# A change to a kernel

A Trainium2 kernel in raw Bass. Each change is traced through the code before it is run; then its result is given, and at the end why.

## The inputs

From the reference program:

~~~python
kernel_name = 'mk_gnn_resnorm_d4_gnn_r32_3a6d0f'
~~~

The reference program's inputs, by name, type and shape:

~~~text
x: float32 [10000, 512]
src: int32 [5000]
dst: int32 [5000]
edge_type_2: int32 [5000]
edge_weight: float32 [5000]
L0_gnn_W1: float32 [512, 256]
L0_gnn_b1: float32 [256]
L0_gnn_W2: float32 [256, 512]
L0_gnn_b2: float32 [512]
L1_gnn_basis1: float32 [30, 512, 512]
L1_gnn_att1: float32 [2, 30]
L1_gnn_gate_w1: float32 [2, 512, 1]
L1_gnn_root1: float32 [512, 512]
L1_gnn_bias1: float32 [512]
L1_gnn_basis2: float32 [30, 512, 512]
L1_gnn_att2: float32 [2, 30]
L1_gnn_gate_w2: float32 [2, 512, 1]
L1_gnn_root2: float32 [512, 512]
L1_gnn_bias2: float32 [512]
L2_gnn_W_qkv: float32 [1536, 512]
L2_gnn_b_qkv: float32 [1536]
L2_gnn_W_ff: float32 [512, 512]
L2_gnn_b_ff: float32 [512]
L3_gnn_W_l: float32 [512, 512]
L3_gnn_W_r: float32 [512, 512]
L3_gnn_b: float32 [512]
~~~

## The kernel

This version passes the check below. Parts that the changes do not touch are left out, as marked.

~~~python
import concourse.bass as bass
from concourse import mybir
from contextlib import ExitStack
F32, F32R, BF16, I32 = mybir.dt.float32, mybir.dt.float32r, mybir.dt.bfloat16, mybir.dt.int32
ALU, ACT, AX = mybir.AluOpType, mybir.ActivationFunctionType, mybir.AxisListType
N, EDGES, DM, DH = 10000, 5000, 512, 256
HEADS, DK = 8, 64
RELATIONS, BASES = 2, 30
NODE_COLS = -(-N // 128)
NODE_SPAN = NODE_COLS * 128
NODE_STEPS = NODE_COLS
ET, EP = 40, 125
D_TILES = -(-EDGES // 128)
# ... lines 14 to 16 left out
def prepare(nc, persist, src, dst, edge_type, edge_weight):
    P = persist
# ... lines 19 to 22 left out
    with ctx:
        def sb(name, shape, dt=F32):
            return ctx.enter_context(nc.sbuf_tensor(name, shape, dt))
        def sem(name):
            return ctx.enter_context(nc.semaphore(name))
        raw_i = sb("raw_i", [ET, 3, EP], I32)
        raw_f = sb("raw_f", [ET, 4, EP])
        edge = sb("edge", [EP, 4, ET])
# ... lines 31 to 56 left out
        table = {d: sb(f"table_{d}", [128, tag[d].cols]) for d in "DS"}
# ... lines 58 to 101 left out
        def _(dve):
# ... lines 103 to 164 left out
            link(nc.vector.tensor_copy(start["D"][:, :], ps_tot["D"][:, 0:NODE_COLS]))
# ... lines 166 to 177 left out
            def advance(d, t, first):
                cols = tag[d].cols
                if first:
                    nc.vector.tensor_copy(table[d][:, :], start[d][:, :]).then_inc(table_step[d], 1)
# ... lines 182 to 185 left out
            def halve(d, t, first):
# ... lines 187 to 189 left out
                nc.vector.tensor_copy(table_hi[d][:, :], table[d][:, :]).then_inc(table_step[d], 1)
# ... lines 191 to 214 left out
            dve.wait_ge(lookup_read["D"], ET)
            dve.wait_ge(lookup_read["S"], ET)
            for d in "DS":
# ... lines 218 to 230 left out
                link(nc.vector.tensor_scalar(value[:, 0, :], edge[:, 0 if d == "D" else 1, :], 1.0, None, ALU.add))
                link(nc.vector.tensor_scalar(value[:, 1, :], edge[:, 3 if d == "D" else 0, :], 1.0, None, ALU.add))
# ... lines 233 to 241 left out
                dve.wait_ge(pe_steps, 6 if d == "D" else 7)
# ... lines 243 to 270 left out
            link(nc.vector.tensor_scalar(mask[:, 0:NODE_COLS], total["D"][:, :], 1.0, None, ALU.max))
# ... lines 272 to 276 left out
            link(nc.vector.tensor_copy(idsT["D"][0:40, :], ps_tot["S"][0:40, 128:256]))
            mark["transposed"] = link(nc.vector.tensor_copy(idsT["S"][:, :], ps_tot["S"][0:41, 256:384]))
            dve.wait_ge(reloaded, 80)
            for n, out in enumerate((P.last_D, P.last_S0, P.last_S1, P.dinv, P.rdeg)):
# ... lines 281 to 301 left out
        def _(pe):
# ... lines 303 to 317 left out
            for d in "DS":
# ... lines 319 to 322 left out
                if d == "D":
# ... lines 324 to 346 left out
            for d in "DS":
                pe.wait_ge(dve_steps, mark["ordering operands " + d])
                if d == "S":
                    pe.wait_ge(dve_steps, mark["sorted D"])
# ... lines 351 to 361 left out
            def weigh(t, begin, end):
                for m in range(3):
                    last = nc.tensor.matmul(ps_edge[:, 0:NODE_COLS], oh_lo["D"][:, bass.ds(t, 1), :].rearrange("p a c -> p (a c)"),
# ... lines 365 to 372 left out
            for n in range(5):
                out = ps_tot["D"][0:NODE_COLS, n * 128:(n + 1) * 128] if n < 4 else ps_tot["S"][0:NODE_COLS, 0:128]
                nc.tensor.transpose(out, node_f[:, n, :], P.ident[:, :])
            nc.tensor.transpose(ps_tot["S"][0:40, 128:256], sorted_f["D"][:, 0, 0:40], P.ident[:, :])
            nc.tensor.transpose(ps_tot["S"][0:41, 256:384], sorted_f["S"][:, 0, 0:41], P.ident[:, :]).then_inc(pe_steps, 1)
        @block.sync
        def _(sp):
# ... lines 380 to 382 left out
            for a, out in ((dst, key_bc["D"]), (src, key_bc["S"]), (edge_type, low_bc)):
# ... lines 384 to 392 left out
            for n in range(5):
                sp.dma_start(col0[:, n:n + 1], pos_dram[n][N - 128:N].rearrange("(p a) -> p a", a=1)).then_inc(reloaded, 16)
# ... lines 395 to 397 left out
def combine_bases(nc, mixed_w, all_att, all_basis):
    QUARTERS = 4
# ... lines 400 to 405 left out
    with ctx:
# ... lines 407 to 431 left out
        def _(act):
            for l in range(2):
                for q in range(QUADS):
                    for c in range(4):
# ... lines 436 to 439 left out
                        nc.scalar.activation(mixed[:, (l * QUADS + q) % 2, 2 * c, :], ps[:, 2 * c % 4, :], ACT.Copy)\
# ... lines 441 to 450 left out
        def _(pe):
            pe.wait_ge(att_loaded, 2 * QUARTERS * RELATIONS * 16)
            for l in range(2):
                for q in range(QUADS):
                    for c in range(4):
                        g = 4 * (l * QUADS + q) + c
                        pe.wait_ge(bases_loaded[c], 16 * (l * QUADS + q + 1))
                        for h in range(GROUPS):
                            if g >= 2:
                                pe.wait_ge(copied_act if h == 0 else copied_dve, g - 1)
                            for j in range(4):
                                col = (4 * h + j) * 512
                                last = nc.tensor.matmul(ps[32 * j:32 * j + 32, (2 * c + h) % 4, :], att[l][:, :],
                                                        bases[:, c, col:col + 512], start=True, stop=True)
                            last.then_inc(mixed_done, 1)
        @block.sync
        def _(sp):
            sp.wait_ge(att_zeroed, 2)
            with nc.allow_non_contiguous_dma(reason="60 coefficients"):
                for l in range(2):
                    for s in range(QUARTERS):
                        for r in range(RELATIONS):
                            col = QUARTERS * r + s
                            sp.dma_start(att[l][s:K:QUARTERS, col:col + 1],
# ... lines 475 to 485 left out
class Ordering:
    def __init__(self, tiles, cols, gather, same_run):
        self.tiles, self.cols, self.gather, self.same_run = tiles, cols, gather, same_run
class Step:
# ... lines 490 to 499 left out
    def back(self, k):
        return Step(self.c - k, self.i)
def pipelined(eng, n, *stages):
    lag = max(l for l, _ in stages)
    head = lag + 4 + (n - lag) % 4
    for j in range(head):
        for l, stage in stages:
            if j >= l:
                stage(Step(j - l))
    with eng.Fori(0, (n - head) // 4) as i:
        for s in range(4):
            for l, stage in stages:
                stage(Step(head + s - l, i))
    for j in range(n, n + lag):
        for l, stage in stages:
            if j - l < n:
                stage(Step(j - l))
PASSES = {"N1": NODE_STEPS, "E1": D_TILES, "N2": NODE_STEPS, "E2": D_TILES, "N3": NODE_STEPS,
          "E3": S_TILES, "N4": NODE_STEPS, "E4": S_TILES, "N5": NODE_STEPS, "E5": D_TILES,
          "E6": D_TILES, "N6": NODE_STEPS, "E7": D_TILES, "N7": NODE_STEPS}
DENSE = ("N1", "N3", "E3", "N4", "E4", "N5", "E5", "E6", "E7", "N7")
TRANSPOSED = ("N1", "E1", "E2", "N3", "E3", "N4", "E4", "N5", "E5", "E6", "E7", "N7")
SCANNED = ("E1", "E2", "E3", "E4", "E6", "E7")
# ... lines 523 to 528 stand in the diff
    def __init__(self, sem, passes, credit=0):
        self.sem, self.credit, self.first, self.last, at = sem, credit, {}, {}, 0
        for p, n in PASSES.items():
            self.first[p] = at
            at += n if p in passes else 0
            self.last[p] = at
    def done(self, p, step):
        return self.sem, step.number(self.credit + self.first[p] + 1)
    def free(self, p, step, depth):
        return self.sem, step.number(self.credit + self.first[p] + 1 - depth)
    def through(self, p):
        return self.sem, self.credit + self.last[p]
class Ring:
    def __init__(self, sems, passes, credit=0):
        self.sems, self.credit, self.first, at = sems, credit, {}, 0
        for p, n in PASSES.items():
# ... lines 545 to 547 left out
    def slot(self, p, step):
        return (self.first[p] + step.c) % 4
    def sem(self, p, step):
        return self.sems[self.slot(p, step)]
    def done(self, p, step):
        return self.sem(p, step), step.quarter(self.first[p])
    def free(self, p, step):
        return self.sem(p, step), step.quarter(self.first[p])
    def through(self, p):
        n = self.first[p] + (PASSES[p] if p in self.passes else 0)
        return [(self.sems[s], self.credit + 16 * len(range(s, n, 4))) for s in range(4)]
def layers_block(nc, P, x, out, par, drams):
    X = drams
    ctx = ExitStack()
    with ctx:
        def sb(name, shape, dt=F32):
            return ctx.enter_context(nc.sbuf_tensor(name, shape, dt))
        def sem(name):
            return ctx.enter_context(nc.semaphore(name))
        rows = sb("rows", [128, 5, 4, DM])
        xin, agg, agg2, res, outs = (rows[:, n, :, :] for n in range(5))
# ... lines 569 to 575 left out
        b1 = sb("b1", [128, DH])
        b2, bias1, bias2, bff, b3 = (sb(n, [128, DM]) for n in ("b2", "bias1", "bias2", "bff", "b3"))
        bqkv = sb("bqkv", [128, 3, DM])
        gate = sb("gate", [128, RELATIONS, DM])
        prod = sb("prod", [128, DM])
        srow = sb("srow", [HEADS, D_TILES * 128])
        scores = sb("scores", [128, 2, HEADS])
        att = sb("att", [HEADS, 2, 128])
        list_col = [sb(f"list_col{n}", [128, 4], I32) for n in range(2)]
        z = sb("z", [128, 4])
        g = sb("g", [128, 4])
        sq = sb("sq", [128, 4])
        rn = sb("rn", [128, 4])
# ... lines 589 to 594 stand in the diff
        pT = ctx.enter_context(nc.psum_tensor("pT", [128, 2, DM], F32))
        pM = ctx.enter_context(nc.psum_tensor("pM", [128, 6, DM], F32))
        loaded = Ring([sem(f"loaded{s}") for s in range(4)], LOADED)
        gathered = Ring([sem(f"gathered{s}") for s in range(4)], GATHERED)
        agg_in = Ring([sem(f"agg_in{s}") for s in range(4)], GATHERS + ("E5",))
# ... lines 600 to 609 stand in the diff
        scanned = Tally(sem("scanned"), SCANNED)
        scaled = Tally(sem("scaled"), ("E1", "E2", "E3", "E4", "E6"))
        gated = Tally(sem("gated"), ("E3", "E4"))
        sigmoid = Tally(sem("sigmoid"), ("E3", "E4"))
        summed = Tally(sem("summed"), ("N2", "N3", "N6"))
        product = Tally(sem("product"), TRANSPOSED, credit=2)
        evacuated = Tally(sem("evacuated"), [p for p in TRANSPOSED if p != "E5"], credit=2)
        added = Tally(sem("added"), ("N2", "N4", "N5"))
        squared = Tally(sem("squared"), ("N3",))
        bounded = Tally(sem("bounded"), ("N3",))
        inv_norm = Tally(sem("inv_norm"), ("N3",))
        silued = Tally(sem("silued"), ("N7",))
        biased = Tally(sem("biased"), ("N7",))
        y_ready = Tally(sem("y_ready"), ("N3", "N5", "N7"))
        bn_done = Tally(sem("bn_done"), NORMED)
        mean_ready = Tally(sem("mean_ready"), NORMED)
        var_ready = Tally(sem("var_ready"), NORMED)
        rstd_ready = Tally(sem("rstd_ready"), NORMED)
        shift_ready = Tally(sem("shift_ready"), NORMED)
        finished = Tally(sem("finished"), ("N2", "N3", "N4", "N5", "N6", "N7"), credit=4)
        scored = Tally(sem("scored"), ("E5",))
        score_T = Tally(sem("score_T"), ("E5",))
        score_kept = Tally(sem("score_kept"), ("E5",))
        qk_added = Tally(sem("qk_added"), ("E5",))
        v_done = Tally(sem("v_done"), ("E5",))
        v_added = Tally(sem("v_added"), ("E5",))
        multiplied = Tally(sem("multiplied"), ("E5",))
        att_cut = Tally(sem("att_cut"), ("E6",))
        att_T = Tally(sem("att_T"), ("E6",))
# ... lines 639 to 645 stand in the diff
        def wait_all(eng, pairs):
            for pair in pairs:
                wait(eng, pair)
        def xin_in(p):
            return loaded if p in LOADED else gathered
        def settle(eng):
            eng.sem_inc(settled, 1)
        def col(table, step):
            return table[:, bass.ds(step.t, 1)]
        def node_rows(array, step):
            return array[N - 128:N, :] if step.i is None and step.c == 0 else \
# ... lines 657 to 665 left out
        WEIGHTS = [("N1", "n", square(par.W1), DM // 128, DH, None),
                   ("E1", "n", square(par.W2), DH // 128, DM, "N1"),
                   ("E3", 0, relation(0, 0), 4, DM, None), ("E3", 1, relation(0, 1), 4, DM, None),
                   ("E3", "n", square(par.root1), 4, DM, "N3"),
                   ("N4", 0, relation(1, 0), 4, DM, "E3"), ("N4", 1, relation(1, 1), 4, DM, "E3"),
                   ("E4", "n", square(par.root2), 4, DM, "N4"),
                   ("N5", 0, square(par.W_qkv[:, 0:DM]), 4, DM, "E4"),
                   ("N5", 1, square(par.W_qkv[:, DM:2 * DM]), 4, DM, "E4"),
                   ("N5", 2, square(par.W_qkv[:, 2 * DM:]), 4, DM, None),
                   ("E5", "n", square(par.W_ff), 4, DM, "N5"),
                   ("N6", 0, square(par.W_l), 4, DM, "E5"), ("N6", 1, square(par.W_r), 4, DM, "E5")]
# ... lines 677 to 680 left out
        def load_weights(sp, p):
            for n, (_, _, source, k, width, _) in weights_before(p):
                if n:
                    sp.wait_ge(w_low, n)
                sp.dma_start(staged[:, 0:k * width].rearrange("p (k n) -> p k n", k=k), source).then_inc(w_loaded, 16)
        def split_weights_high(act, p):
            for n, (_, place, _, k, width, after) in weights_before(p):
                act.wait_ge(w_loaded, 16 * (n + 1))
                if after:
                    wait(act, product.through(after))
                src = staged[:, 0:k * width].rearrange("p (k n) -> p k n", k=k)
                nc.scalar.activation(halves(place)[0][:, 0:k, 0:width], src, ACT.Copy).then_inc(w_high, 1)
        def split_weights_low(dve, p):
            for n, (_, place, _, k, width, after) in weights_before(p):
                dve.wait_ge(w_high, n + 1)
                src = staged[:, 0:k * width].rearrange("p (k n) -> p k n", k=k)
                hi, lo = halves(place)
                nc.vector.tensor_tensor(lo[:, 0:k, 0:width], src, hi[:, 0:k, 0:width].bitcast(F32), ALU.subtract)\
                    .then_inc(w_low, 1)
        XIN_USED = {"N1": transposed, "E1": scaled, "N2": summed, "E2": scaled, "N3": summed, "E3": scaled,
                    "N4": transposed, "E4": scaled, "N5": transposed, "E5": transposed, "E6": scaled,
                    "N6": summed, "E7": transposed, "N7": transposed}
        PT_USED = {p: scanned if p in SCANNED else split for p in TRANSPOSED}
        AGG_USED = {"N2": summed, "N3": summed, "N4": evacuated, "N5": evacuated, "E5": transposed,
                    "N6": summed, "N7": silued}
        OUT_FILLED = {p: evacuated if p in ("N1", "E1", "E2", "E3", "E4", "E6", "E7") else
                      v_added if p == "E5" else finished for p in PASSES}
        STORES = {"N1": X.h, "E1": X.r1, "N2": X.g, "E2": X.r2, "N3": X.x1, "E3": X.r3, "N4": X.hb, "E4": X.r4,
                  "N5": X.x2, "E5": X.v, "E6": X.r5, "N6": X.x3, "E7": X.r6, "N7": out}
        LOADS = {"N1": x, "N2": X.h, "N3": X.g, "N4": X.x1, "N5": X.hb, "E6": X.v, "N6": X.x2, "N7": X.x3}
        STORE_LAG = {p: {"N5": 8, "N7": 9}.get(p, 7) for p in PASSES}
        WIDTH = {p: DH if p in ("N1", "E1", "N2", "E2") else DM for p in PASSES}
        IN_WIDTH = {p: DH if p in ("E1", "N2", "E2", "N3") else DM for p in PASSES}
        NAMES = list(PASSES)
        def before(p, passes):
            return ([q for q in NAMES[:NAMES.index(p)] if q in passes] or [None])[-1]
        block = ctx.enter_context(nc.Block())
        @block.sync
        def _(sp):
            for n, (a, source) in enumerate((
                    (b1, par.b1), (b2, par.b2), (bias1, par.bias1), (bias2, par.bias2), (bff, par.b_ff), (b3, par.b3))):
                sp.dma_start(a[:, :], source.partition_broadcast(128)).then_inc(consts_loaded, 16)
            sp.dma_start(bqkv[:, :, :].rearrange("p a n -> p (a n)"), par.b_qkv.partition_broadcast(128))\
                .then_inc(consts_loaded, 16)
            for p, n in PASSES.items():
                load_weights(sp, p)
                edge = p[0] == "E"
                if p in ("E3", "E4"):
                    if p == "E4":
                        wait(sp, gated.through("E3"))
                    sp.dma_start(gate[:, :, :].rearrange("p a n -> p (a n)"),
                                 par.gate[p == "E4"].rearrange("r d a -> (r d a)").partition_broadcast(128))\
                        .then_inc(consts_loaded, 16)
                if p in LOADS:
                    q = before(p, PASSES)
                    if q:
                        wait(sp, XIN_USED[q].through(q))
                    if p == "E6":
                        sp.wait_ge(softmax, 8)
                    if p != "N1":
                        maker = {"N2": "N1", "N3": "N2", "N4": "N3", "N5": "N4", "E6": "E5", "N6": "N5", "N7": "N6"}[p]
                        wait_all(sp, stored.through(maker))
                def load(step, p=p, edge=edge):
                    if step.c >= 4:
                        wait(sp, XIN_USED[p].free(p, step, 4))
                    at = (edge_rows if edge else node_rows)(LOADS[p], step)
                    s = loaded.slot(p, step)
                    sp.dma_start(xin[:, s, 0:IN_WIDTH[p]], at).then_inc(loaded.sem(p, step), 16)
                def load_residual(step, p=p):
                    s = res_in.slot(p, step)
                    if step.c >= 4:
                        wait(sp, y_ready.free(p, step, 4))
                    source = {"N3": x, "N5": X.x1, "N7": X.x3}[p]
                    sp.dma_start(res[:, s, :], node_rows(source, step)).then_inc(res_in.sem(p, step), 16)
                def store(step, p=p, edge=edge):
                    wait(sp, OUT_FILLED[p].done(p, step))
                    at = (edge_rows if edge else node_rows)(STORES[p], step)
                    sp.dma_start(at, outs[:, stored.slot(p, step), 0:WIDTH[p]]).then_inc(stored.sem(p, step), 16)
                if p in RESIDUAL:
                    q = before(p, RESIDUAL)
                    if q:
                        wait(sp, y_ready.through(q))
                    pipelined(sp, n, (0, load), (RESIDUAL[p], load_residual), (STORE_LAG[p], store))
                elif p in LOADS:
                    pipelined(sp, n, (0, load), (STORE_LAG[p], store))
                else:
                    pipelined(sp, n, (0, store))
            wait_all(sp, stored.through("N7"))
        @block.gpsimd
        def _(pool):
            pool.sem_inc(product.sem, 2)
            pool.sem_inc(evacuated.sem, 2)
            pool.sem_inc(finished.sem, 4)
            for s in range(4):
# ... lines 775 to 785 stand in the diff
                    bounds_check=source.shape[0] - 1, oob_is_err=False).then_inc(ring.sem(p, step), 16)
            for p, n in PASSES.items():
                src_pass = {"E1": "N1", "N2": "E1", "E2": "N2", "N3": "E2", "E3": "N3", "N4": "E3", "E4": "N4",
                            "N5": "E4", "E5": "N5", "N6": "E6", "E7": "N6", "N7": "E7"}.get(p)
                if not src_pass:
                    continue
                wait_all(pool, stored.through(src_pass))
                source = STORES[src_pass]
                edge = p[0] == "E"
                q = before(p, PASSES)
                if edge:
                    wait(pool, XIN_USED[q].through(q))
                qa = before(p, AGG_USED)
# ... lines 799 to 804 stand in the diff
                            settle(pool)
                        side = P.S if p in ("E3", "E4") else P.D
                        gather(p, step, gathered, xin, IN_WIDTH[p], side.gather, source, list_col[0], list_copied)
# ... lines 808 to 830 stand in the diff
                    settle(pool)
                    nc.gpsimd.tensor_scalar(sq[:, s:s + 1], sq[:, s:s + 1], 1e-24, None, ALU.max).then_inc(bounded.sem, 1)
                    wait(pool, bounded.done(p, step))
                    nc.gpsimd.tensor_tensor(rn[:, s:s + 1], sq[:, s:s + 1], half[:, 0:1], ALU.pow).then_inc(inv_norm.sem, 1)
                def inverse_std(step, p=p):
                    s = step.c % 4
# ... lines 837 to 842 stand in the diff
                    stages += [({"N3": 6, "N5": 5, "N6": 4, "N7": 6}[p], inverse_std)]
                pipelined(pool, n, *stages)
        @block.tensor
        def _(pe):
            def transpose(p, step, tile, width, bank=None, tell=True):
                s = step.c % 2 if bank is None else bank
                for k in range(width // 128):
                    last = nc.tensor.transpose(pT[:, s, k * 128:(k + 1) * 128], tile[:, k * 128:(k + 1) * 128], P.ident[:, :])
                if tell:
                    last.then_inc(transposed.sem, 1)
            def multiply(dst, hi, lo, w_hi, w_lo, k_tiles, width):
                for k in range(k_tiles):
                    at = slice(k * 128, (k + 1) * 128)
                    nc.tensor.matmul(dst[:, 0:width], hi[:, at], w_hi(k), start=k == 0, stop=False)
                    nc.tensor.matmul(dst[:, 0:width], hi[:, at], w_lo(k), start=False, stop=False)
                    last = nc.tensor.matmul(dst[:, 0:width], lo[:, at], w_hi(k), start=False, stop=k == k_tiles - 1)
                return last
            for p, n in PASSES.items():
                if p not in TRANSPOSED:
                    continue
                q = before(p, TRANSPOSED)
                if q:
                    wait(pe, PT_USED[q].through(q))
                    wait(pe, evacuated.through(q))
# ... lines 867 to 869 left out
                def turn(step, p=p):
                    s4, s2 = step.c % 4, step.c % 2
                    if p in ("N1", "N4", "N5", "N7", "E7"):
                        wait(pe, xin_in(p).done(p, step))
                        tile = xin[:, xin_in(p).slot(p, step), :]
                    elif p == "N3":
# ... lines 876 to 882 left out
                    transpose(p, step, tile, DH if p in ("E1", "E2", "N3") else DM)
                def turn_back(step, p=p):
# ... lines 885 to 887 left out
                    for k in range(DH // 128):
# ... lines 889 to 891 left out
                def dense(step, p=p):
# ... lines 893 to 900 left out
                    elif p in ("E7", "N7"):
                        place = 0 if p == "E7" else 1
                        w_hi, w_lo = (lambda k: we_hi[:, place, k, :]), (lambda k: we_lo[:, place, k, :])
                    else:
                        width = DH if p == "N1" else DM
                        w_hi, w_lo = (lambda k: wn_hi[:, k, 0:width]), (lambda k: wn_lo[:, k, 0:width])
                    multiply(pM[:, s2, :], xT_hi[:, s2, :], xT_lo[:, s2, :], w_hi, w_lo,
                             2 if p == "N3" else 4, DH if p == "N1" else DM).then_inc(product.sem, 1)
                def turn_pair(step, p=p):
                    wait(pe, xin_in(p).done(p, step))
                    wait(pe, agg_in.done(p, step))
                    if step.c >= 1:
                        wait(pe, split.free(p, step, 1))
                    transpose(p, step, xin[:, xin_in(p).slot(p, step), :], DM, 0, False)
                    transpose(p, step, agg[:, agg_in.slot(p, step), :], DM, 1)
# ... lines 916 to 934 left out
                def turn_att(step, p=p):
# ... lines 936 to 939 left out
                    settle(pe)
                    nc.tensor.transpose(pM[:, 4 + s2, 0:HEADS], att[:, s2, :], P.ident[0:HEADS, 0:HEADS])\
                        .then_inc(att_T.sem, 1)
                if p in ("E1", "E2"):
                    pipelined(pe, n, (0, turn), (1, turn_back))
                elif p == "E5":
                    pipelined(pe, n, (0, turn_pair), (1, qkv), (2, turn_scores))
                elif p == "E6":
                    pipelined(pe, n, (0, turn_att), (1, turn), (3, dense))
                elif p in ("E3", "E4", "E7"):
                    pipelined(pe, n, (0, turn), (2, dense))
                else:
                    pipelined(pe, n, (0, turn), (1, dense))
# ... lines 953 to 958 stand in the diff
                    wait(act, product.through(before(p, TRANSPOSED)))
                def take_high(step, p=p):
                    s2 = step.c % 2
                    wait(act, scanned.done(p, step) if p in SCANNED else transposed.done(p, step))
                    wait(act, product.free(p, step, 2))
                    width = DH if p == "N3" else DM
                    source = scan[:, s2, 0:width] if p in SCANNED else pT[:, s2, 0:width]
                    nc.scalar.activation(xT_hi[:, s2, 0:width], source, ACT.Copy).then_inc(high.sem, 1)
                def take_high_pair(step, p=p):
                    s2 = step.c % 2
                    wait(act, transposed.done(p, step))
                    wait(act, product.free(p, step, 2))
                    nc.scalar.activation(xT_hi[:, s2, :], pT[:, 0, :], ACT.Copy)
                    nc.scalar.activation(rT_hi[:, s2, :], pT[:, 1, :], ACT.Copy).then_inc(high.sem, 1)
                def h_out(step, p=p):
                    wait(act, product.done(p, step))
                    wait(act, stored.free(p, step))
                    settle(act)
                    nc.scalar.activation(outs[:, stored.slot(p, step), 0:DH], pM[:, step.c % 2, 0:DH], ACT.Copy,
                                         scale=col(P.dinv, step)).then_inc(evacuated.sem, 1)
                def scale_edge(step, p=p):
# ... lines 980 to 983 left out
                    width = IN_WIDTH[p]
# ... lines 985 to 989 left out
                    else:
                        settle(act)
                        scale = col(P.weights, step)
                    nc.scalar.activation(y[:, s, 0:width], xin[:, xin_in(p).slot(p, step), 0:width], ACT.Copy, scale=scale)\
                        .then_inc(scaled.sem, 1)
                def copy_out(step, p=p):
                    wait(act, product.done(p, step))
                    wait(act, stored.free(p, step))
                    nc.scalar.activation(outs[:, stored.slot(p, step), 0:WIDTH[p]], pM[:, step.c % 2, 0:WIDTH[p]], ACT.Copy)\
                        .then_inc(evacuated.sem, 1)
# ... lines 1000 to 1007 stand in the diff
                    nc.scalar.activation(outs[:, stored.slot(p, step), :], y[:, step.c % 4, :], ACT.Relu)\
                        .then_inc(finished.sem, 1)
                def sum_squares(step, p=p):
                    s = step.c % 4
                    wait(act, evacuated.done(p, step))
                    if step.c >= 1:
                        wait(act, squared.free(p, step, 1))
                    nc.scalar.activation(prod[:, :], y[:, s, :], ACT.Square, accum_out=sq[:, s:s + 1])\
                        .then_inc(squared.sem, 1)
                def silu(step, p=p):
# ... lines 1018 to 1020 left out
                    nc.scalar.activation(scan[:, step.c % 2, :], agg[:, agg_in.slot(p, step), :], ACT.Silu).then_inc(silued.sem, 1)
                def norm_out(step, p=p):
                    s = step.c % 4
                    wait(act, shift_ready.done(p, step))
                    wait(act, stored.free(p, step))
                    nc.scalar.activation(outs[:, stored.slot(p, step), :], y[:, s, :], ACT.Identity,
                                         scale=rstd[:, s:s + 1], bias=nb[:, s:s + 1]).then_inc(finished.sem, 1)
                def keep_scores(step, p=p):
                    wait(act, score_T.done(p, step))
                    settle(act)
                    nc.scalar.activation(srow[:, bass.ds(step.number(0, 128), 128)], pM[0:HEADS, 5, 0:128], ACT.Copy,
                                         scale=float(DK) ** -0.5).then_inc(score_kept.sem, 1)
                def cut_att(step, p=p):
                    if step.c >= 2:
                        wait(act, att_T.free(p, step, 2))
# ... lines 1036 to 1056 stand in the diff
                    nc.scalar.activation(srow[:, :], srow[:, :], ACT.Exp).then_inc(exps, 1)
                    act.wait_ge(softmax, 8)
                elif p == "E6":
                    pipelined(act, n, (0, cut_att), (2, take_high))
                elif p == "N6":
                    pipelined(act, n, (6, norm_out), (0, prefill))
                elif p == "E7":
                    pipelined(act, n, (0, take_high), (3, copy_out))
                elif p == "N7":
                    pipelined(act, n, (0, take_high), (3, silu), (7, norm_out))
        @block.vector
        def _(dve):
            dve.wait_ge(consts_loaded, 7 * 16)
            for p, n in PASSES.items():
                split_weights_low(dve, p)
                dp = DM if p not in ("E1", "E2") else DH
                if p in ("E3", "E4"):
                    type0 = dve.value_load(P.type0_tiles[0:1, 0:1], min_val=0, max_val=S_TILES)
                    dve.wait_ge(consts_loaded, (8 if p == "E3" else 9) * 16)
                def take_low(step, p=p):
                    s2 = step.c % 2
                    wait(dve, high.done(p, step))
                    width = DH if p == "N3" else DM
                    source = scan[:, s2, 0:width] if p in SCANNED else pT[:, s2, 0:width]
                    nc.vector.tensor_tensor(xT_lo[:, s2, 0:width], source, xT_hi[:, s2, 0:width].bitcast(F32),
# ... lines 1082 to 1088 left out
                def run_sums(step, p=p, dp=dp):
                    s2 = step.c % 2
                    side = P.S if p in ("E3", "E4") else P.D
# ... lines 1092 to 1094 left out
                    if step.c >= 2:
                        wait(dve, product.free(p, step, 2) if p in ("E1", "E2") else split.free(p, step, 2))
# ... lines 1097 to 1103 left out
                def sum_rows(step, p=p):
                    s = step.c % 4
                    wait(dve, xin_in(p).done(p, step))
                    wait(dve, agg_in.done(p, step))
                    width = DM if p == "N6" else DH
                    if p == "N3":
                        if step.c >= 2:
                            wait(dve, transposed.free(p, step, 2))
                        into = scan[:, step.c % 2, 0:width]
                    else:
                        wait(dve, finished.free(p, step, 4))
                        into = y[:, s, 0:width]
                    nc.vector.tensor_tensor(into, xin[:, xin_in(p).slot(p, step), 0:width],
                                            agg[:, agg_in.slot(p, step), 0:width], ALU.add).then_inc(summed.sem, 1)
                def scale_rows(step, p=p):
                    s = step.c % 4
                    wait(dve, summed.done(p, step))
                    nc.vector.scalar_tensor_tensor(y[:, s, 0:DH], y[:, s, 0:DH], col(P.dinv, step), b1[:, :],
                                                   ALU.mult, ALU.add).then_inc(added.sem, 1)
                def relu_scaled(step, p=p):
                    wait(dve, added.done(p, step))
                    wait(dve, stored.free(p, step))
                    nc.vector.tensor_scalar(outs[:, stored.slot(p, step), 0:DH], y[:, step.c % 4, 0:DH], 0.0,
                                            col(P.dinv, step), ALU.max, ALU.mult).then_inc(finished.sem, 1)
                def gcn_out(step, p=p):
                    wait(dve, product.done(p, step))
                    wait(dve, finished.free(p, step, 4))
                    nc.vector.scalar_tensor_tensor(y[:, step.c % 4, :], pM[:, step.c % 2, :], col(P.dinv, step), b2[:, :],
                                                   ALU.mult, ALU.add).then_inc(evacuated.sem, 1)
                def normalise(step, p=p):
# ... lines 1134 to 1136 left out
                    nc.vector.scalar_tensor_tensor(y[:, s, :], y[:, s, :], rn[:, s:s + 1], res[:, res_in.slot(p, step), :],
                                                   ALU.mult, ALU.add).then_inc(y_ready.sem, 1)
                def statistics(step, p=p):
                    s = step.c % 4
                    wait(dve, (summed if p == "N6" else y_ready).done(p, step))
                    nc.vector.bn_stats(stats[:, s, :], y[:, s, :]).then_inc(bn_done.sem, 1)
                def variance(step, p=p):
                    s = step.c % 4
                    wait(dve, bn_done.done(p, step))
                    settle(dve)
# ... lines 1147 to 1154 left out
                def dot_gate(step, p=p):
# ... lines 1156 to 1162 left out
                    nc.vector.scalar_tensor_tensor(
                        prod[:, :], xin[:, xin_in(p).slot(p, step), :], 1.0,
                        gate[:, bass.ds(kind, 1), :].rearrange("p a n -> p (a n)"),
                        ALU.mult, ALU.mult, accum_out=z[:, s:s + 1]).then_inc(gated.sem, 1)
                def message_out(step, p=p):
                    wait(dve, product.done(p, step))
                    wait(dve, stored.free(p, step))
                    bias = {"E3": bias1, "E4": bias2, "E6": bff}[p]
                    scale = 1.0 if p == "E6" else col(P.is_type0, step)
                    nc.vector.scalar_tensor_tensor(outs[:, stored.slot(p, step), :], bias[:, :], scale, pM[:, step.c % 2, :],
                                                   ALU.mult, ALU.add).then_inc(evacuated.sem, 1)
                def add_first(step, p=p):
                    wait(dve, product.done(p, step))
                    wait(dve, agg_in.done(p, step))
                    wait(dve, finished.free(p, step, 4))
                    nc.vector.tensor_tensor(y[:, step.c % 4, :], pM[:, step.c % 2, :], agg[:, agg_in.slot(p, step), :],
                                            ALU.add).then_inc(evacuated.sem, 1)
                def add_second(step, p=p):
                    s = step.c % 4
                    wait(dve, evacuated.done(p, step))
                    wait(dve, agg2_in.done(p, step))
                    nc.vector.tensor_tensor(y[:, s, :], y[:, s, :], agg2[:, agg2_in.slot(p, step), :], ALU.add)\
                        .then_inc(added.sem, 1)
                def add_residual(step, p=p):
                    s = step.c % 4
                    wait(dve, added.done(p, step))
                    wait(dve, res_in.done(p, step))
                    nc.vector.tensor_tensor(y[:, s, :], y[:, s, :], res[:, res_in.slot(p, step), :], ALU.add)\
                        .then_inc(y_ready.sem, 1)
                def add_values(step, p=p):
                    wait(dve, v_done.done(p, step))
                    wait(dve, stored.free(p, step))
                    nc.vector.tensor_tensor(outs[:, stored.slot(p, step), :], pM[:, 4, :], bqkv[:, 2, :], ALU.add)\
# ... lines 1196 to 1214 left out
                def weigh_values(step, p=p):
# ... lines 1216 to 1220 left out
                    nc.vector.tensor_tensor(
                        y[:, s, :].rearrange("p (h d) -> p h d", h=HEADS),
                        xin[:, xin_in(p).slot(p, step), :].rearrange("p (h d) -> p h d", h=HEADS),
                        pM[:, 4 + step.c % 2, 0:HEADS].unsqueeze(2).broadcast_to([128, HEADS, DK]), ALU.mult)\
                        .then_inc(scaled.sem, 1)
                def sage_sum(step, p=p):
                    wait(dve, product.done(p, step))
                    wait(dve, agg_in.done(p, step))
                    tile = agg[:, agg_in.slot(p, step), :]
                    nc.vector.scalar_tensor_tensor(tile, tile, col(P.rdeg, step), pM[:, step.c % 2, :],
                                                   ALU.mult, ALU.add).then_inc(evacuated.sem, 1)
                def sage_bias(step, p=p):
                    tile = agg[:, agg_in.slot(p, step), :]
                    wait(dve, evacuated.done(p, step))
                    nc.vector.tensor_tensor(tile, tile, b3[:, :], ALU.add).then_inc(biased.sem, 1)
                def sage_residual(step, p=p):
# ... lines 1237 to 1240 left out
                    nc.vector.tensor_tensor(y[:, s, :], scan[:, step.c % 2, :], res[:, res_in.slot(p, step), :], ALU.add)\
                        .then_inc(y_ready.sem, 1)
                def soft_max(dve):
                    E = D_TILES * 128
# ... lines 1245 to 1247 left out
                    same = P.D.same_run[0:HEADS, :]
                    wait(dve, score_kept.through("E5"))
# ... lines 1250 to 1266 left out
                if p == "N1":
                    pipelined(dve, n, (0, take_low))
                elif p in ("E1", "E2"):
                    pipelined(dve, n, (0, run_sums))
                elif p == "N2":
                    pipelined(dve, n, (0, sum_rows), (1, scale_rows), (2, relu_scaled))
                elif p == "N3":
                    pipelined(dve, n, (4, statistics), (0, sum_rows), (4, variance), (1, take_low), (2, gcn_out), (3, normalise),
                              (5, shift))
                elif p in ("E3", "E4"):
                    pipelined(dve, n, (0, dot_gate), (1, run_sums), (2, take_low), (3, message_out))
                elif p == "N4":
                    pipelined(dve, n, (0, take_low), (1, add_first), (2, add_second))
                elif p == "N5":
                    pipelined(dve, n, (3, statistics), (0, take_low), (3, variance), (2, add_second), (4, shift),
                              (1, add_first), (2, add_residual))
                elif p == "E5":
                    pipelined(dve, n, (0, take_low_pair), (1, add_values), (1, add_qk), (1, multiply_qk), (1, score))
                    soft_max(dve)
                elif p == "E6":
                    pipelined(dve, n, (0, weigh_values), (1, run_sums), (2, take_low), (3, message_out))
                elif p == "N6":
                    pipelined(dve, n, (1, statistics), (3, shift), (1, variance), (0, sum_rows))
                elif p == "E7":
                    pipelined(dve, n, (0, run_sums), (1, take_low))
                elif p == "N7":
                    pipelined(dve, n, (5, statistics), (0, take_low), (5, variance), (1, sage_sum), (6, shift),
                              (4, sage_residual), (2, sage_bias))
def gnn_kernel(nc, x, src, dst, edge_type, edge_weight, par, out):
    ctx = ExitStack()
    with ctx:
        def sb(name, shape, dt=F32):
            return ctx.enter_context(nc.sbuf_tensor(name, shape, dt))
        def dram(name, rows, width):
            return nc.dram_tensor("rows_" + name, [rows, width], F32).ap()
        P = Named()
        P.ident = sb("ident", [128, 128])
        P.D = Ordering(D_TILES, NODE_COLS, sb("gather_D", [128, D_TILES], I32),
                       sb("same_run_D", [128, D_TILES * 128 + 1], BF16))
        P.S = Ordering(S_TILES, 2 * NODE_COLS, sb("gather_S", [128, S_TILES], I32),
                       sb("same_run_S", [128, S_TILES * 128 + 1], BF16))
        P.receivers, P.weights = sb("receivers", [128, D_TILES], I32), sb("weights", [128, D_TILES])
        P.type0_tiles, P.is_type0 = sb("type0_tiles", [128, 1], I32), sb("is_type0", [128, S_TILES])
        P.last_D, P.last_S0, P.last_S1 = (sb(n, [128, NODE_STEPS], I32) for n in ("last_D", "last_S0", "last_S1"))
        P.dinv, P.rdeg = sb("dinv", [128, NODE_STEPS]), sb("rdeg", [128, NODE_STEPS])
        X = Named()
# ... lines 1313 to 1342 left out
    par.root1, par.root2, par.bias1, par.bias2 = (aps[f"L1_gnn_{n}"] for n in ("root1", "root2", "bias1", "bias2"))
# ... lines 1344 to 1348 left out
~~~

## The check

Each version is built for the chip and then run in the instruction-level simulator with its race detector on. The run must end, and the outputs must be finite and agree with the reference within bounds. A version can fail by a data race, a semaphore race, a deadlock, NaN or inf, wrong values, a read of memory that it has not written, or a refusal by the build. The simulator fills memory that was never written with NaN and refuses most reads of bytes that still belong to an earlier tile.

## Change 1, to the kernel above

~~~diff
--- before.py
+++ after.py
@@ -523,6 +523,7 @@
 GATHERS = ("N2", "N3", "N4", "N5", "N6", "N7")
 GATHERED = ("E1", "E2", "E3", "E4", "E5", "E7")
 LOADED = tuple(p for p in PASSES if p not in GATHERED)
+LISTED = ("E1", "N2", "E2", "N4", "N5")
 RESIDUAL = {"N3": 0, "N5": 0, "N7": 2}
 NORMED = ("N3", "N5", "N6", "N7")
 class Tally:
@@ -589,6 +590,7 @@
         stats = sb("stats", [128, 4, 6])
         mv = sb("mv", [128, 4, 2])
         ve = sb("ve", [128, 4])
+        zero = sb("zero", [128, 1])
         half = sb("half", [128, 1])
         rstd = sb("rstd", [128, 4])
         nb = sb("nb", [128, 4])
@@ -600,10 +602,12 @@
         agg2_in = Ring([sem(f"agg2_in{s}") for s in range(4)], ("N4", "N5"))
         res_in = Ring([sem(f"res_in{s}") for s in range(4)], RESIDUAL)
         stored = Ring([sem(f"stored{s}") for s in range(4)], PASSES, credit=16)
-        list_copied = Tally(sem("list_copied"), GATHERS + GATHERED)
-        list_copied2 = Tally(sem("list_copied2"), ("N4", "N5", "E5"))
-        prefilled = Tally(sem("prefilled"), GATHERS)
-        prefilled2 = Tally(sem("prefilled2"), ("N4", "N5"))
+        list_copied = Tally(sem("list_copied"), [p for p in GATHERS + GATHERED if p not in LISTED])
+        list_copied2 = Tally(sem("list_copied2"), ("E5",))
+        listed = Tally(sem("listed"), LISTED)
+        listed2 = Tally(sem("listed2"), ("N4", "N5"))
+        prefilled = Tally(sem("prefilled"), ("N3", "N7"))
+        bias_filled = Tally(sem("bias_filled"), ("N6",))
         transposed = Tally(sem("transposed"), TRANSPOSED)
         high = Tally(sem("high"), DENSE)
         split = Tally(sem("split"), DENSE)
@@ -639,7 +643,7 @@
         softmax = sem("softmax")
         exps = sem("exps")
         w_loaded, w_high, w_low = sem("w_loaded"), sem("w_high"), sem("w_low")
-        consts_loaded, half_set = sem("consts_loaded"), sem("half_set")
+        consts_loaded, half_set, zero_set = sem("consts_loaded"), sem("half_set"), sem("zero_set")
         settled = sem("settled")
         def wait(eng, pair):
             eng.wait_ge(pair[0], pair[1])
@@ -775,11 +779,13 @@
                 pool.sem_inc(stored.sems[s], 16)
             nc.gpsimd.memset(half[:, :], -0.5).then_inc(half_set, 1)
             pool.wait_ge(half_set, 1)
+            nc.gpsimd.memset(zero[:, :], 0.0).then_inc(zero_set, 1)
             def gather(p, step, ring, tile, width, table, source, column, copied):
                 s = ring.slot(p, step)
-                nc.gpsimd.tensor_copy(column[:, s:s + 1], col(table, step)).then_inc(copied.sem, 1)
-                wait(pool, copied.done(p, step))
-                settle(pool)
+                if p not in LISTED:
+                    nc.gpsimd.tensor_copy(column[:, s:s + 1], col(table, step)).then_inc(copied.sem, 1)
+                    wait(pool, copied.done(p, step))
+                    settle(pool)
                 pool.indirect_dma_start(
                     out=tile[:, s, 0:width], out_offset=None, in_=source,
                     in_offset=bass.IndirectOffsetOnAxis(ap=column[:, s:s + 1], axis=0),
@@ -799,6 +805,16 @@
                 if p in AGG_USED and qa:
                     wait(pool, AGG_USED[qa].through(qa))
                 def gathers(step, p=p, source=source, edge=edge):
+                    if p in LISTED:
+                        wait(pool, listed.done(p, step))
+                        settle(pool)
+                        if edge:
+                            gather(p, step, gathered, xin, DH, P.D.gather, source, list_col[0], None)
+                        elif p == "N2":
+                            gather(p, step, agg_in, agg, DH, P.last_D, source, list_col[0], None)
+                        else:
+                            gather(p, step, agg_in, agg, DM, P.last_S0, source, list_col[0], None)
+                        return
                     if edge:
                         if step.c >= 4:
                             wait(pool, XIN_USED[p].free(p, step, 4))
@@ -808,23 +824,19 @@
                         if p == "E5":
                             gather(p, step, agg_in, agg, DM, P.receivers, source, list_col[1], list_copied2)
                         return
-                    width = DH if p in ("N2", "N3") else DM
-                    if p in ("N2", "N3", "N7"):
+                    width = DH if p == "N3" else DM
+                    if p in ("N3", "N7"):
                         if step.c >= 4:
                             wait(pool, AGG_USED[p].free(p, step, 4))
                             settle(pool)
                         nc.gpsimd.memset(agg[:, agg_in.slot(p, step), 0:width], 0.0).then_inc(prefilled.sem, 1)
-                    wait(pool, prefilled.done(p, step))
+                    wait(pool, (prefilled if p in ("N3", "N7") else bias_filled).done(p, step))
                     settle(pool)
-                    gather(p, step, agg_in, agg, width, P.last_S0 if p in ("N4", "N5") else P.last_D, source, list_col[0], list_copied)
-                    if p in ("N4", "N5"):
-                        if step.c >= 4 or p == "N5":
-                            wait(pool, added.free(p, step, 4) if step.c >= 4 else added.through("N4"))
-                            settle(pool)
-                        nc.gpsimd.memset(agg2[:, agg2_in.slot(p, step), :], 0.0).then_inc(prefilled2.sem, 1)
-                        wait(pool, prefilled2.done(p, step))
-                        settle(pool)
-                        gather(p, step, agg2_in, agg2, DM, P.last_S1, source, list_col[1], list_copied2)
+                    gather(p, step, agg_in, agg, width, P.last_D, source, list_col[0], list_copied)
+                def gather_second(step, p=p, source=source):
+                    wait(pool, listed2.done(p, step))
+                    settle(pool)
+                    gather(p, step, agg2_in, agg2, DM, P.last_S1, source, list_col[1], None)
                 def inverse_norm(step, p=p):
                     s = step.c % 4
                     wait(pool, squared.done(p, step))
@@ -837,6 +849,8 @@
                     wait(pool, var_ready.done(p, step))
                     nc.gpsimd.tensor_tensor(rstd[:, s:s + 1], ve[:, s:s + 1], half[:, 0:1], ALU.pow).then_inc(rstd_ready.sem, 1)
                 stages = [(0, gathers)]
+                if p in ("N4", "N5"):
+                    stages += [(1, gather_second)]
                 if p == "N3":
                     stages += [(4, inverse_norm)]
                 if p in NORMED:
@@ -953,6 +967,7 @@
         @block.scalar
         def _(act):
             act.wait_ge(consts_loaded, 7 * 16)
+            act.wait_ge(zero_set, 1)
             for p, n in PASSES.items():
                 split_weights_high(act, p)
                 if p in DENSE and p != "N1":
@@ -1000,8 +1015,32 @@
                 def prefill(step, p=p):
                     if step.c >= 4:
                         wait(act, AGG_USED[p].free(p, step, 4))
-                    bias = {"N4": bias1, "N5": bias2, "N6": bff}[p]
-                    nc.scalar.activation(agg[:, agg_in.slot(p, step), :], bias[:, :], ACT.Copy).then_inc(prefilled.sem, 1)
+                    nc.scalar.activation(agg[:, agg_in.slot(p, step), :], bff[:, :], ACT.Copy).then_inc(bias_filled.sem, 1)
+                def list_edges(step, p=p):
+                    if step.c >= 4:
+                        wait(act, gathered.done(p, step.back(4)))
+                        wait(act, XIN_USED[p].free(p, step, 4))
+                    settle(act)
+                    s = gathered.slot(p, step)
+                    nc.scalar.activation(list_col[0][:, s:s + 1], col(P.D.gather, step), ACT.Copy).then_inc(listed.sem, 1)
+                def list_nodes(step, p=p):
+                    s = agg_in.slot(p, step)
+                    if step.c >= 4:
+                        wait(act, agg_in.done(p, step.back(4)))
+                        wait(act, AGG_USED[p].free(p, step, 4))
+                    if p == "N2":
+                        nc.scalar.activation(agg[:, s, 0:DH], zero[:, 0:1].broadcast_to([128, DH]), ACT.Copy)
+                    else:
+                        nc.scalar.activation(agg[:, s, :], (bias1 if p == "N4" else bias2)[:, :], ACT.Copy)
+                    nc.scalar.activation(list_col[0][:, s:s + 1], col(P.last_D if p == "N2" else P.last_S0, step), ACT.Copy)\
+                        .then_inc(listed.sem, 1)
+                def list_second(step, p=p):
+                    s = agg2_in.slot(p, step)
+                    if step.c >= 4:
+                        wait(act, agg2_in.done(p, step.back(4)))
+                        wait(act, added.free(p, step, 4))
+                    nc.scalar.activation(agg2[:, s, :], zero[:, 0:1].broadcast_to([128, DM]), ACT.Copy)
+                    nc.scalar.activation(list_col[1][:, s:s + 1], col(P.last_S1, step), ACT.Copy).then_inc(listed2.sem, 1)
                 def relu_out(step, p=p):
                     wait(act, added.done(p, step))
                     wait(act, stored.free(p, step))
@@ -1036,21 +1075,33 @@
                         settle(act)
                     nc.scalar.activation(att[:, step.c % 2, :], srow[:, bass.ds(step.number(0, 128), 128)], ACT.Copy)\
                         .then_inc(att_cut.sem, 1)
-                if p in ("N4", "N5", "N6"):
+                if p in ("N2", "N4", "N5", "N6") and before(p, AGG_USED):
                     qa = before(p, AGG_USED)
                     wait(act, AGG_USED[qa].through(qa))
+                    wait_all(act, agg_in.through(qa))
+                if p == "N5":
+                    wait(act, added.through("N4"))
+                    wait_all(act, agg2_in.through("N4"))
+                if p in LISTED:
+                    wait_all(act, gathered.through(p if p[0] == "N" else before(p, GATHERED) or "N1"))
+                    wait_all(act, agg_in.through(before(p, PASSES)))
+                if p in ("E1", "E2"):
+                    q = before(p, PASSES)
+                    wait(act, XIN_USED[q].through(q))
                 if p == "N1":
                     pipelined(act, n, (0, take_high), (2, h_out))
                 elif p in ("E1", "E2"):
-                    pipelined(act, n, (0, scale_edge), (2, copy_out))
+                    pipelined(act, n, (0, list_edges), (2, scale_edge), (4, copy_out))
+                elif p == "N2":
+                    pipelined(act, n, (0, list_nodes))
                 elif p == "N3":
                     pipelined(act, n, (6, norm_out), (0, take_high), (2, sum_squares))
                 elif p in ("E3", "E4"):
                     pipelined(act, n, (0, scale_edge), (1, take_high))
                 elif p == "N4":
-                    pipelined(act, n, (0, prefill), (2, take_high), (5, relu_out))
+                    pipelined(act, n, (0, list_nodes), (1, list_second), (2, take_high), (5, relu_out))
                 elif p == "N5":
-                    pipelined(act, n, (0, prefill), (2, take_high), (7, norm_out))
+                    pipelined(act, n, (0, list_nodes), (1, list_second), (2, take_high), (7, norm_out))
                 elif p == "E5":
                     pipelined(act, n, (0, take_high_pair), (2, keep_scores))
                     act.wait_ge(softmax, 4)
~~~

### Trace

1. The diff, hunk by hunk.
- `LISTED` = E1, N2, E2, N4, N5.
- New SBUF tensor `zero` [128,1].
- Tallies: `listed`, `listed2`, `bias_filled` added, `prefilled2` gone; `list_copied`, `list_copied2` and `prefilled` cover fewer passes.
- Semaphore `zero_set`; Pool memsets `zero`; `gather` skips its index copy when listed.
- Pool `gathers` gets a listed branch; the second gather becomes stage `gather_second` at lag 1.
- ACT waits `zero_set` and gains `list_edges`, `list_nodes`, `list_second`, which write `list_col[0]`, `list_col[1]`, `agg`, `agg2`.
- ACT gets pass-start waits; E1/E2 lags become 0/2/4; N2 gains an ACT stage.

2. Tally counts. `prefilled` is incremented in N3 and N7 only: N3 targets 1..79, N7 80..158, matching `Tally.first`. `bias_filled` runs 1..79 in N6. `listed` runs E1 1..40, N2 41..119, E2 120..159, N4 160..238, N5 239..317, one increment per step on ACT. `listed2` runs 1..158. `list_copied2` is left with E5, its only remaining Pool copy. Each semaphore has one incrementing engine, so counts agree.

3. Can ACT overwrite an index column a gather still reads? In `list_edges`, E1 step 4 waits `gathered.done(p, step.back(4))`, slot 0 at 16, then writes slot 0. Steps 0..3 follow `gathered.through("N1")`, which is 0. In E2 (40 earlier gathers, slot 0 again first) the start waits `gathered.through("E1")` = 160 per slot and `agg_in.through("N2")`: 79 gathers, slots 0..2 at 320, slot 3 at 304. Both rings share `list_col[0]` and both are drained.

4. The other listed passes. N2 waits `gathered.through("N2")`; N2 is not in that ring, so the total is E1's 40. N4 drains gathers through E3 and `agg_in.through("E3")`, N2 plus N3. N5 drains E4's gathers and N4's. Pool's own earlier `tensor_copy` into the column precedes its DMA, whose completion ACT has waited for.

5. Passes back on Pool: N3 writes `list_col[0]` after `stored.through("E2")`, which stands behind every E2 gather. E5 rewrites `list_col[1]` after `stored.through("N5")`; each N5 store follows `added`, which follows `agg2_in.done`. Closed by those chains.

6. Are tile buffers protected now that Pool dropped its waits? For E1 step t, ACT waits `XIN_USED[p].free(p, step, 4)`, i.e. `scaled` for t-4, before incrementing `listed`; Pool waits `listed.done`. For the first four steps Pool still waits `XIN_USED[q].through(q)`. For N2/N4/N5, `list_nodes` waits `agg_in.done(back(4))` and `AGG_USED[p].free(...)`, `summed` or `evacuated`. N4's first fills follow `summed.through("N3")`; N5's follow `evacuated.through("N4")`. `agg2` reuse waits `added.free(p, step, 4)`, and N5 starts after `added.through("N4")` and `agg2_in.through("N4")`.

7. The fill of `agg` has no increment of its own; the following column copy carries `listed`. Does that cover the fill? The Trainium skill's PSUM page says the ScalarE queue is strict FIFO and that engine-attached updates fire on completion. It also warns, on the VectorE page, of same-engine results consumed too early, but no ACT instruction here reads the fill. The accepted `take_high_pair` has the same form, two activations with `high` on the second and both outputs consumed by other engines, so the checker's model of ACT covers it.

8. Semaphore races on DMA rings. The skill's DMA page warns that two in-flight DMAs on one semaphore can meet each other's wait. Slot s of `agg_in` at N4 step t is issued only after `listed(t)`, after ACT saw t-4 complete. The same holds for `gathered` and `agg2_in`. At N6, ACT waits `agg_in.through("E5")`, and N6's first DMA waits `bias_filled`, which comes later. No early increment fits.

9. Deadlock, E1. ACT trip j issues list(j), scale(j-2), copy_out(j-4). List(j) needs scaled(j-4), issued in trip j-2. Copy_out(t) in trip t+4 needs PE's `turn_back(t)`, behind `turn(t+1)`, which needs scaled(t+1) from trip t+3. The gap between scale and copy_out is still 2. With n=40, head = 8 and the loop has 8 trips; dynamic steps keep c >= 4, so `back(4)` is never negative.

10. Deadlock, N4. `list_second(t)` in ACT trip t+1 needs added(t-4), DVE trip t-2, whose `take_low(t-2)` needs high(t-2), issued in ACT trip t. `list_nodes(t)` needs DVE trip t-3 and high(t-3), ACT trip t-1. Pool trip t+1 issues gathers(t+1), then gather_second(t), needing ACT trip t+1 only. `relu_out(t)` in trip t+5 needs DVE trip t+2 and high(t+2) from trip t+4.

11. Deadlock, N5. DVE places `shift` before `add_first`. `list_nodes(t)` needs evacuated(t-4), DVE trip t-3, behind shift(t-7), which needs rstd(t-7) from Pool trip t-2. That needs listed(t-2) and listed2(t-3), both in ACT trip t-2. `norm_out(t)` in trip t+7 needs shift(t), DVE trip t+4, whose take_low(t+4) needs high from ACT trip t+6; Pool trip t+5 needs only ACT trip t+5. `y` reuse by add_first(t+2) needs norm_out(t-2), trip t+5. No cycle.

12. N2 and pass-start waits. ACT waits there only for work of earlier passes. N2 fills depend on `summed(t-4)`, DVE work that itself needs agg gathers already listed.

13. Values and operands. `zero` is written by Pool before `zero_set`, which ACT awaits once. Its broadcast is a step-0 read of SBUF. N2 fills DH columns and gathers DH; N4/N5 use `bias1`/`bias2` and DM as before. Index columns pass ACT's fp32: exact below 2^24, ample for 5000 or 10000. The out-of-range marker in `last_*` is built in lines left out; fp32 should carry it. The `settle` calls stay before the listed DMAs and before the dynamic column read that follows waits directly.

14. `scale_edge` waits partly in omitted lines, but its stage only moves later and its per-step thresholds do not depend on the lag. Four bytes of SBUF and three semaphores net are small growth.

15. Weighing: no fault was met. The riskiest new access is ACT's write of `list_col[0]`, shared by two rings, at a pass start; `wait_all(act, gathered.through(...))` and `wait_all(act, agg_in.through(...))` close it. Residual risk is int32 copies on ACT and the unprinted marker value. The forecast is that the version passes.

Verdict before the run: it passes the check (chance of passing: 82 in 100).

### Result

The version passed the check.

## Why change 1 passed

A near version deadlocked:

~~~text
DeadlockException: Deadlock detected!
simulate(): machine quiescent with 14 timeline(s) still parked — deadlock:
  Core 0: PL waits for an instruction of its own.
  The program has branches, so an instruction said to be still to come may never run.
  Core 0: PL is stuck at I-3286 (EventSemaphore, just before kernel.py:788): list_copied (Sem153) is 1 and must be >= 80. PL I-3293 (TensorCopy, kernel.py:785) would add 1, but comes 5 instructions after this wait, on the same engine; 77 more instructions would add to it.
[cut]
~~~

From that version to this one (the hunks that bear on the fault; 5 others are left out):

~~~diff
--- before.py
+++ after.py
@@ -603,7 +603,8 @@
         res_in = Ring([sem(f"res_in{s}") for s in range(4)], RESIDUAL)
         stored = Ring([sem(f"stored{s}") for s in range(4)], PASSES, credit=16)
-        list_copied = Tally(sem("list_copied"), [p for p in PASSES if p not in LISTED])
+        list_copied = Tally(sem("list_copied"), [p for p in GATHERS + GATHERED if p not in LISTED])
         list_copied2 = Tally(sem("list_copied2"), ("E5",))
         listed = Tally(sem("listed"), LISTED)
+        listed2 = Tally(sem("listed2"), ("N4", "N5"))
         prefilled = Tally(sem("prefilled"), ("N3", "N7"))
         bias_filled = Tally(sem("bias_filled"), ("N6",))
~~~

The count behind `list_copied` is the place where the change could most easily have broken. `Tally.first` adds a pass's full trip count for every member, so every member must really make the Pool `tensor_copy`. Here the members are `[p for p in GATHERS + GATHERED if p not in LISTED]`. N1 and E6 gather nothing and stay out. E1, N2 and E2 are listed and make no copy. `first["N3"]` is therefore 0, and N3's first wait asks for 1.

The near version used `[p for p in PASSES if p not in LISTED]`, which counts N1's 79 trips although N1 has no copy. `first["N3"]` became 79 and N3's first wait asked for 79 + 1 = 80. The message shows exactly that: `list_copied` is 1 after one copy, must be >= 80, and the next copy stands behind the wait on Pool itself. E6 would have added a further 40 from N6 on; not run, since the stop came first. The deciding rule comes from the code: `done` counts from `first`, and `first` trusts the pass list. The split into `gather_second` and `list_second` plays no part in this message, and what it does alone is not run.

On a chip. No chip run of this version is shown, and a pass in the simulator leaves that open.

The trace in hindsight. The forecast was right. No step closed the `list_copied` risk. Step 2 came nearest, but it counted only the other tallies. Its words "Each semaphore has one incrementing engine, so counts agree" are false as a reason: the near version's `list_copied` also has Pool alone as incrementer, yet has 1 where 80 is asked. The printed membership does give 0 for `first["N3"]`, but the trace never formed that number. Steps 3 and 4 close the shared index columns, steps 6 and 8 the tiles and rings, and steps 9 to 11 the stage order. Step 9 leaned on left-out lines for `turn` and `turn_back`, step 13 for the marker in `last_*`, step 14 for `scale_edge`. The pass settles these doubts for the simulator.

To carry over. When a change moves increments off a counted semaphore, recompute the base of the first remaining pass and check that every pass in its list really performs the increment; a single incrementing engine does not make the count right.
